# A change to a kernel

A Trainium2 kernel in raw Bass. Each change is traced through the code before it is run; then its result is given, and at the end why.

## The inputs

From the reference program:

~~~python
kernel_name = 'mk_gnn_resnorm_d2_gnn_r8_24be26'
~~~

The reference program's inputs, by name, type and shape:

~~~text
x: float32 [12500, 64]
src: int32 [212500]
dst: int32 [212500]
edge_attr_16: float32 [212500, 16]
L0_gnn_W1: float32 [144, 64]
L0_gnn_b1: float32 [64]
L0_gnn_W2: float32 [144, 64]
L0_gnn_b2: float32 [64]
L0_gnn_W3: float32 [144, 64]
L0_gnn_b3: float32 [64]
L1_gnn_W_edge: float32 [2, 64, 16]
L1_gnn_b_edge: float32 [2, 64]
L1_gnn_W_pre: float32 [2, 64, 192]
L1_gnn_b_pre: float32 [2, 64]
L1_gnn_W_post: float32 [2, 64, 1024]
L1_gnn_b_post: float32 [2, 64]
L1_gnn_W_lin: float32 [2, 64, 64]
L1_gnn_b_lin: float32 [2, 64]
L1_gnn_bn_gamma: float32 [2, 64]
L1_gnn_bn_beta: float32 [2, 64]
~~~

## The kernel

This version passes the check below. Parts that the changes do not touch are left out, as marked.

~~~python
from contextlib import ExitStack
import numpy as np
import concourse.bass as bass
from concourse import mybir
F32 = mybir.dt.float32
I32 = mybir.dt.int32
I16 = mybir.dt.int16
BF16 = mybir.dt.bfloat16
F16 = mybir.dt.float16
ALU = mybir.AluOpType
ACT = mybir.ActivationFunctionType
AX_X = mybir.AxisListType.X
N, E, D, FE = 12500, 212500, 64, 16
# ... lines 14 to 17 left out
NG = -(-E // (GE * SLOTS)) * SLOTS
# ... lines 19 to 24 left out
BLOCKS = -(-N // P)
# ... lines 26 to 30 left out
GC = 11
KINDS = "EPEP"
TURN = len(KINDS)
POS_P = [p for p in range(TURN) if KINDS[p] == "P"]
POS_E = [p for p in range(TURN) if KINDS[p] == "E"]
OF_E = slice(POS_E[0], None, 2)
OF_P = slice(POS_P[0], None, 2)
NQ = len(POS_E)
KT = 38
NGC = TURN * KT
NE = NQ * KT
GEC = GC * P
COLS = NGC * GC
# ... lines 44 to 57 left out
LAYERS = 2
def gate(eng):
    eng.nop(nofuse=True)
# ... lines 61 to 71 left out
        def sem(name):
            sems.append(nc.alloc_semaphore(name + tag))
            return sems[-1]
# ... lines 75 to 92 left out
        We, be, Wp, bp, Wo, bo, Wl, bl, bn_g, bn_b = (t[layer] for t in weights)
# ... lines 94 to 122 left out
        for to, of in self.loads:
# ... lines 124 to 167 left out
def prepare(chip, x_pad, src_cols, dst_pad, dst_cols, heads, col_ends, col_heads, firsts, slot_heads, flags, parts,
# ... lines 169 to 173 left out
    with ExitStack() as ctx:
        sb, ps, sem = chip.scope(ctx)
# ... lines 176 to 180 left out
        first = sb("first", [P, NG], I32)
# ... lines 182 to 200 left out
        counts_e = sb("counts_e", [1, NE])
        sums = sb("sums", [1, 4, NGC + 1])
        head = sb("head", [P, NE], I32)
# ... lines 204 to 229 left out
        s_kept = sem("s_kept")
# ... lines 231 to 243 left out
        dense = lambda t: groups(t[:, 0:COLS])[:, :, OF_E, :]
        @block.sync
        def _(sp):
# ... lines 247 to 270 left out
            for rows_of_it, tile in ((kept.ends, pna_ends), (kept.regs, pna_regs)):
                sp.dma_start(rows_of_it, tile[:, :, :]).then_inc(s_kept, 16)
            count = 32
            for layer, w in enumerate(ws):
                sp.wait_ge(steps[layer].s_done, 1)
                sp.wait_ge(steps[layer].s_one, 2)
                for rows_of_it, tile in zip(kept.weights[layer], w.tiles):
                    sp.dma_start(rows_of_it, tile.ap()).then_inc(s_kept, 16)
                    count += 16
            sp.wait_ge(s_kept, count)
# ... lines 281 to 301 left out
        def _(v):
# ... lines 303 to 313 left out
            v.memset(chip.lo[:, NE + 1, :], 0.0)
            v.memset(chip.code[:, 0, :], -1.0)
            v.memset(chip.code[:, NE + 1, :], -1.0)
# ... lines 317 to 356 left out
            then(v.tensor_tensor(within[:, :, :, :], dense(cur), dense(col_head), ALU.subtract))
# ... lines 358 to 362 left out
            tables = [t[:, 1:NE + 1, :].rearrange("p (h s) j -> p h s j", s=NQ) for t in (chip.lo, chip.code)]
            then(v.tensor_scalar(digit[:, 0], dense(src), 7, None, ALU.arith_shift_right))
            then(v.tensor_scalar(digit[:, 1], dense(src), P - 1, None, ALU.bitwise_and))
# ... lines 366 to 401 left out
            windows(chip.eregs, 0, counts_e[:, :], NE, chip.rare[:, 2:3])
# ... lines 403 to 409 left out
            of_group = first[:, :].unsqueeze(2).broadcast_to([P, NG, G])
# ... lines 411 to 439 left out
        def _(act):
# ... lines 441 to 443 left out
            act.dma_start(first[:, :], heads[0:1, :].broadcast_to([P, NG])).then_inc(s_nxt, 16)
# ... lines 445 to 477 left out
        before = load_entry(chip, eng, 1, entry, 0, NG * NP // P)
# ... lines 479 to 484 left out
        before = read(row + 1, 0, NGC * most)
# ... lines 486 to 528 left out
def conv_pass(chip, layer, table, src_cols, ea_cols, W, bias, out_rows, counted, degree_rows=None):
    nc = chip.nc
    acc, hs, adj = chip.acc, chip.hs, chip.adj
    first, last = layer == 0, layer == LAYERS
    hots = list(range(TURN)) if first else POS_P
    H = len(hots)
    nth = {pos: n for n, pos in enumerate(hots)}
    M = KC if first else D
    WINDOWS, BASE = (0 if first else 2), 4
    EM = NQ * GC
# ... lines 539 to 541 left out
    WIDE = PARTS + EA + 1 if first else PARTS
    with ExitStack() as ctx:
        sb, ps, sem = chip.scope(ctx)
        idx = sb("idx", [P, len(POS_P), GC], I32)
        data = sb("data", [P, len(POS_P), GC, WIDE], BF16)
# ... lines 547 to 551 left out
        if first:
# ... lines 553 to 570 left out
        if first:
# ... lines 572 to 575 left out
        p_end = ps("p_end", [P, CH])
        p_z = ps("p_z", [P, CH])
        p_part = ps("p_part", [P, CH])
        p_node = ps("p_node", [P, CH])
        s_idx = [sem(f"s_idx{p}") for p in range(len(POS_P))]
        s_row = [sem(f"s_row{p}") for p in range(len(POS_P))]
        s_w = sem("s_w")
        s_pick = sem("s_pick")
        s_hs = sem("s_hs")
        s_hot = sem("s_hot")
        s_part = sem("s_part")
        s_by_place = sem("s_by_place")
        s_by_feature = sem("s_by_feature")
        s_added = sem("s_added")
        s_hot_x = sem("s_hot_x")
        s_part_x = sem("s_part_x")
        s_added_x = sem("s_added_x")
        s_near = sem("s_near")
        s_idx_x = sem("s_idx_x")
        s_row_x = sem("s_row_x")
        s_ea_x = sem("s_ea_x")
        s_ea_step_x = sem("s_ea_step_x")
        s_code = sem("s_code")
        s_pair = sem("s_pair")
        s_count = sem("s_count")
        s_adj = sem("s_adj")
        s_adj_end = sem("s_adj_end")
        s_kept = sem("s_kept")
        s_load = [sem(f"s_load{i}") for i in (0, 1)]
        s_z = sem("s_z")
        s_zs = sem("s_zs")
        s_to_window = sem("s_to_window")
        s_dense = sem("s_dense")
        s_dense_added = sem("s_dense_added")
        s_far = sem("s_far")
        s_far_pair = sem("s_far_pair")
        s_far_count = sem("s_far_count")
        s_far_adj = sem("s_far_adj")
        s_far_z = sem("s_far_z")
        s_far_zs = sem("s_far_zs")
        s_far_dense = sem("s_far_dense")
        s_far_added = sem("s_far_added")
        s_sums_in = sem("s_sums_in")
        s_turned = sem("s_turned")
        s_h_t = sem("s_h_t")
        s_sums = sem("s_sums")
        s_part_s = sem("s_part_s")
        s_own = sem("s_own")
        s_conv = sem("s_conv")
        s_step = sem("s_step")
        s_h = sem("s_h")
        s_nodes = sem("s_nodes")
        s_out = sem("s_out")
        s_ea = [sem(f"s_ea{i}") for i in (0, 1)]
# ... lines 630 to 632 left out
        def seldom(eng, kind, body):
            total = eng.value_load(chip.rare[0:1, kind:kind + 1], min_val=0, max_val=NGC * BLOCKS * P)
            with eng.If(total > 0):
                with eng.Fori(0, KT) as k:
                    body(k)
        def further_windows_of(eng, body):
            seldom(eng, 0 if first else 1, lambda k: [repeats(
                eng, chip.cregs, WINDOWS, k * TURN + (pos + 1), lambda m, x, pos=pos: body(k, pos, m, x), NP // P)
                for pos in hots])
        def far_turns(eng, body):
            seldom(eng, 2, lambda k: [repeats(
                eng, chip.eregs, 0, k * NQ + (q + 1), lambda m, x, q=q: body(k, q, m, x), BLOCKS * P // WX + 1)
                for q in range(NQ)])
        done_with = lambda pos: [q for q, p in enumerate(POS_E) if p + 1 == pos]
        dense_before = lambda pos: sum(p + 1 < pos for p in POS_E)
        @block.sync
        def _(sp):
            def load_ea(k, n):
                sp.dma_start(ea[:, n % 2], ea_cols[:, bass.ds(k * (TURN * GC) + n * GC, GC), :])\
                  .then_inc(s_ea[n % 2], 16)
            def store(n):
                sp.wait_ge(s_h, n + 1)
                sp.wait_ge(s_out, n * 16 + 32)
# ... lines 656 to 668 stand in the diff
                sp.dma_start(adj[:, q % 2, :, :].rearrange("p h n -> p (h n)"),
                             counted[bass.ds(k * NQ + q, 1)].rearrange("a p n -> (a p) n")).then_inc(s_load[q % 2], 16)
            def further(k, pos, m, x):
                sp.wait_ge(s_added_x, x)
                gate(sp)
                sp.dma_start(rare_ea[:, :, :], ea_cols[:, bass.ds(k * (TURN * GC) + pos * GC, GC), :]).then_inc(s_ea_x, 16)
            if first:
                for n in (0, 1):
                    load_ea(0, n)
                further_windows_of(sp, further)
            else:
                sp.dma_start(hs[:, :, :], table.rearrange("(c p) f -> p c f", p=P)).then_inc(s_hs, 16)
            with sp.Fori(0, KT) as k:
                for pos in range(TURN):
                    if first:
                        sp.wait_ge(s_ea_step, k * (4 * TURN) + (4 * pos + 4))
                        gate(sp)
                        load_ea(k, pos + 2)
                    elif pos in POS_E:
# ... lines 688 to 700 stand in the diff
                pool.wait_ge(s_idx_x, x)
                gate(pool)
                for j in range(GC):
                    pool.indirect_dma_start(
                        out=rare_data[:, j, 0:PARTS], out_offset=None, in_=table[:, :],
                        in_offset=bass.IndirectOffsetOnAxis(ap=rare_idx[:, j:j + 1], axis=0),
                    ).then_inc(s_row_x, 16)
            further_windows_of(pool, further)
            with pool.Fori(0, KT) as k:
                for p, pos in enumerate(POS_P):
                    pool.wait_ge(s_idx[p], k + 1)
                    pool.wait_ge(s_part, k * H + (nth[pos] + 1))
                    gate(pool)
                    for j in range(GC):
                        pool.indirect_dma_start(
                            out=data[:, p, j, 0:PARTS], out_offset=None, in_=table[:, :],
                            in_offset=bass.IndirectOffsetOnAxis(ap=idx[:, p, j:j + 1], axis=0),
                        ).then_inc(s_row[p], 16)
        @block.tensor
        def _(pe):
            columns = lambda pos: slice(0, WIDE) if pos in POS_P else slice(PARTS, PARTS + EA)
            def rows_of_edges(pos, slot, j):
                return data[:, slot, j, :] if slot is not None else dense_ea[:, j, 0:EA]
            def products(pos, slot):
                par = nth[pos] % 2
# ... lines 726 to 729 left out
            def by_feature(n):
                to = lambda rows: p_node[0:rows, 2 * P:3 * P]
                if hots[n] not in POS_P:
                    return pe.matmul(to(EA), by_place[:, PARTS:PARTS + EA], chip.ident[:, :], start=True, stop=True)
                if first:
# ... lines 735 to 740 left out
            def further_products(pos):
                to = lambda rows: p_part[0:rows, 0:P]
                for j in range(GC):
                    if pos not in POS_P:
# ... lines 745 to 754 left out
                return with_ea(False, True) if pos in POS_P else mm
# ... lines 756 to 761 left out
                gate(pe)
            def far(k, q, m, x):
                for i in range(GC):
                    pe.wait_ge(s_far_pair, x * GC + (i + 1 - GC))
                    gate(pe)
                    pe.matmul(p_count[:, 0, 0, 0:BLOCKS * WX], far_low[:, :], far_high,
                              start=(i == 0), stop=(i == GC - 1)).then_inc(s_far_count, 1)
                pe.wait_ge(s_far_adj, x)
                gate(pe)
                for hi in range(BLOCKS):
                    mm = pe.matmul(p_z[0:WX, 0:PARTS], far_adj[:, hi, :], hs[:, hi, :],
                                   start=(hi == 0), stop=(hi == BLOCKS - 1))
                mm.then_inc(s_far_z, 1)
                pe.wait_ge(s_far_zs, x)
                gate(pe)
                for n in range(3):
                    mm = pe.matmul(p_node[0:D, 0:P], zs[0:WX, n * D:(n + 1) * D], chip.ident[0:WX, :],
                                   start=(n == 0), stop=(n == 2))
                mm.then_inc(s_far_dense, 1)
                pe.wait_ge(s_far_added, x + 1)
                gate(pe)
            def turn(k, pos):
                n = nth[pos]
# ... lines 785 to 791 stand in the diff
                n = nth[pos]
                if slot is not None:
                    pe.wait_ge(s_row[slot], k * (16 * GC) + 16 * GC)
                pe.wait_ge(s_hot, k * H + (H + n + 1))
# ... lines 796 to 802 stand in the diff
                        pe.wait_ge(s_pair, k * EM + (m + 1))
                        pe.wait_ge(s_adj, k * EM + (m + 1))
                        if i == 0:
                            pe.wait_ge(s_adj_end, k * (2 * NQ) + (2 * q + 1))
                        if i == SUB_B:
                            pe.wait_ge(s_adj_end, k * (2 * NQ) + (2 * q + 2))
                        gate(pe)
                        b = i % SUB_B
                        pe.matmul(p_end[:, b * (HI_B * WIN):(b + 1) * (HI_B * WIN)], low_hot[:, q % 2, i, :],
                                  high_hot[:, m % 2, SPLIT:], start=True, stop=True)
                        for a in range(2):
                            mm = pe.matmul(p_count[:, m % 2, a, 0:BANK], low_hot[:, q % 2, i, :],
                                           high_hot[:, m % 2, a * BANK:(a + 1) * BANK], start=True, stop=True)
                        mm.then_inc(s_count, 1)
                    if i == 0 and first:
                        pe.wait_ge(s_adj, k * EM + (q * GC + 2))
                        pe.wait_ge(s_adj_end, k * (2 * NQ) + (2 * q + 1))
                        gate(pe)
                    if i == 0 and not first:
                        pe.wait_ge(s_load[(q + 1) % 2], k * (8 * NQ) + 16 * ((q + 1) // 2 + 1 - q % 2))
                        gate(pe)
# ... lines 824 to 831 stand in the diff
                pe.wait_ge(s_to_window, k * NQ + (q + 1))
                pe.wait_ge(s_dense_added, k * NQ + (q + 1))
                pe.wait_ge(s_nodes, k + 1)
                pe.wait_ge(s_added, added)
                gate(pe)
                for n in range(3):
                    mm = pe.matmul(p_node[0:D, 0:P], zs[:, n * D:(n + 1) * D], to_window[:, :],
                                   start=(n == 0), stop=(n == 2))
                mm.then_inc(s_dense, 1)
            def convolve(n):
                for b in range(QUAD):
                    for m in range(3):
                        at = hs[:, bass.ds(n * QUAD + b, 1), m * D:(m + 1) * D].rearrange("p a f -> p (a f)")
                        mm = pe.matmul(p_z[0:D, b * P:(b + 1) * P], at, chip.identb[:, :], start=(m == 0), stop=(m == 2))
                mm.then_inc(s_turned, 1)
                pe.wait_ge(s_sums_in, n + 1)
                pe.wait_ge(s_part_s, n + 1)
                gate(pe)
                for b in range(QUAD):
                    mm = pe.matmul(p_part[:, b * (D + 1):(b + 1) * (D + 1)], sums[:, b * P:(b + 1) * P], wsum[:, :],
                                   start=True, stop=True)
                mm.then_inc(s_sums, 1)
                pe.wait_ge(s_h_t, n + 1)
                pe.wait_ge(s_conv, n + 1)
                gate(pe)
                for b in range(QUAD):
                    mm = pe.matmul(p_node[:, b * D:(b + 1) * D], h_t[:, b * P:(b + 1) * P], wa[:, :], start=True, stop=True)
                mm.then_inc(s_own, 1)
                pe.wait_ge(s_part_s, n + 2)
                gate(pe)
            pe.wait_ge(s_w, 16 * 6)
            pe.wait_ge(s_pick, 1)
            if not first:
                pe.wait_ge(s_hs, 16)
            further_windows_of(pe, further)
            far_turns(pe, far)
            with pe.Fori(0, KT) as k:
                for pos in range(TURN):
                    if pos in POS_P:
                        by_window(k, pos, POS_P.index(pos))
# ... lines 872 to 889 stand in the diff
            gate(pe)
            finished_quads(chip, pe, KT - 1, convolve)
        @block.scalar
        def _(act):
            for p, pos in enumerate(POS_P):
                nc.scalar.copy(idx[:, p, :], chip.src[:, pos * GC:(pos + 1) * GC]).then_inc(s_idx[p], 1)
            act.dma_start(wa[:, :], W[0:D, :]).then_inc(s_w, 16)
            act.dma_start(wsum[0:D, 0:D], W[D:2 * D, :]).then_inc(s_w, 16)
            for n in range(3):
                act.dma_start(wsum[D + n * FE:D + (n + 1) * FE, 0:D], W[2 * D:, :]).then_inc(s_w, 16)
            act.dma_start(wsum[KC - 1:KC, 0:D], bias.rearrange("(a f) -> a f", a=1)).then_inc(s_w, 16)
            nc.scalar.copy(wsum[:, D:], chip.ident[0:KC, KC - 1:KC]).then_inc(s_pick, 1)
            if degrees:
                degrees.scalar(nc, act)
            def evacuate(k, q):
                act.wait_ge(s_kept, k * (16 * NQ) + (16 * q + 16))
                for i in range(GC):
                    m = q * GC + i
                    act.wait_ge(s_count, k * EM + (m + 3))
# ... lines 909 to 914 stand in the diff
                act.wait_ge(s_by_feature, k * H + (n + 1))
                gate(act)
                cols = slice(0, WIDE) if pos in POS_P else slice(PARTS, PARTS + EA)
                nc.scalar.copy(by_place[:, cols], p_part[:, cols])\
                  .then_inc(s_by_place, 1)
            def copy_z(k, q):
                act.wait_ge(s_z, k * NQ + (q + 2))
                nc.scalar.copy(zs[:, :], p_z[:, 0:PARTS]).then_inc(s_zs, 1)
            def further(k, pos, m, x):
                act.wait_ge(s_added_x, x)
                gate(act)
                nc.scalar.copy(rare_idx[:, :], chip.src[:, bass.ds(k * (TURN * GC) + pos * GC, GC)]).then_inc(s_idx_x, 1)
            def far(k, q, m, x):
                act.wait_ge(s_far_count, x * GC)
                nc.scalar.copy(far_adj[:, :, :], p_count[:, 0, 0, 0:BLOCKS * WX].rearrange("p (h w) -> p h w", w=WX))\
                  .then_inc(s_far_adj, 1)
                act.wait_ge(s_far_z, x)
                nc.scalar.copy(zs[0:WX, :], p_z[0:WX, 0:PARTS]).then_inc(s_far_zs, 1)
            def stage(n):
                act.wait_ge(s_sums, n + 1)
                gate(act)
                nc.scalar.copy(sums[:, :], acc[0:KC, bass.ds(n * (QUAD * P), QUAD * P)]).then_inc(s_sums_in, 1)
                act.wait_ge(s_turned, n + 1)
# ... lines 938 to 940 left out
                nc.scalar.copy(part_s[:, :, :].rearrange("p b f -> p (b f)"), p_part[:, 0:QUAD * (D + 1)])\
                  .then_inc(s_part_s, 1)
            def nodes(k):
                def summed():
                    act.wait_ge(s_added, k * H + 1)
                    act.wait_ge(s_dense_added, k * NQ + 2)
                finished_quads(chip, act, k - 1, stage, summed)
            further_windows_of(act, further)
            far_turns(act, far)
            with act.Fori(0, KT) as k:
                for pos in range(TURN):
                    if pos in POS_P:
                        p = POS_P.index(pos)
                        act.wait_ge(s_row[p], k * (16 * GC) + 16 * GC)
                        gate(act)
                        nc.scalar.copy(idx[:, p, :], chip.src[:, bass.ds(k * (TURN * GC) + (TURN + pos) * GC, GC)])\
                          .then_inc(s_idx[p], 1)
                        copy_places(k, pos)
                        if pos == POS_P[-1]:
                            nodes(k)
                    else:
                        q = POS_E.index(pos)
                        if first:
# ... lines 964 to 971 stand in the diff
                return k * TURN + (hots[n] + 2) if n < H else k * TURN + (TURN + hots[n - H] + 2)
            def build_hot(k, n):
                places = chip.place[:, bass.ds(place_of(k, n), 1), :].rearrange("p a j -> p (a j)")
                return v.tensor_tensor(hot[:, n % 2], chip.ramp16[:, :].unsqueeze(1).broadcast_to([P, GC, P]),
                                       places.unsqueeze(2).broadcast_to([P, GC, P]), ALU.is_equal)
            def build_beyond(m):
                for j in range(GC):
                    ins = v.tensor_scalar(rare_hot[:, j, :], chip.ramp16[:, :], near[:, j:j + 1],
                                          chip.shifts[:, bass.ds(m, 1)], ALU.subtract, ALU.is_equal)
                return ins
            def split_in_three(of, to, s, count):
                part = lambda m: to[:, :, m * FE:(m + 1) * FE]
                v.tensor_copy(part(0), of).then_inc(s, 1)
                v.wait_ge(s, count + 1)
                v.tensor_tensor(of, of, part(0), ALU.subtract).then_inc(s, 1)
                v.wait_ge(s, count + 2)
                v.tensor_copy(part(1), of).then_inc(s, 1)
                v.wait_ge(s, count + 3)
                v.tensor_tensor(part(2), of, part(1), ALU.subtract).then_inc(s, 1)
            def split_ea(k, n):
                b, pos = n % 2, hots[n % H]
                to = data[:, POS_P.index(pos), :, PARTS:] if pos in POS_P else dense_ea
                v.wait_ge(s_ea[b], k * (16 * TURN // 2) + 16 * (n // 2 + 1))
                split_in_three(ea[:, b], to, s_ea_step, k * (4 * TURN) + 4 * n)
            def prepare_hot(k, n, begun=True):
                if begun:
                    v.wait_ge(s_part, k * H + (H + n - 1))
                if first:
                    split_ea(k, n)
                build_hot(k, n).then_inc(s_hot, 1)
# ... lines 1002 to 1004 left out
            def finish(k, pos):
                n = nth[pos]
                base = v.value_load(chip.cregs[0:1, BASE, bass.ds(k * TURN + (pos + 1), 1)], min_val=0, max_val=N)
                rows, at = (slice(0, M), M) if pos in POS_P else (slice(D, KC), EA)
                to = acc[rows, window(base, 0)]
                v.wait_ge(s_by_feature, k * H + (n + 2))
                v.wait_ge(s_added, k * H + (n + 1))
                v.wait_ge(s_dense_added, k * NQ + (dense_before(pos + 1) + 1))
                v.tensor_tensor(to, to, p_node[0:at, 2 * P:3 * P], ALU.add).then_inc(s_added, 1)
            def further(k, pos, m, x):
                rows, at = (slice(0, M), M) if pos in POS_P else (slice(D, KC), EA)
                base = v.value_load(chip.cregs[0:1, BASE, bass.ds(k * TURN + (pos + 1), 1)], min_val=0, max_val=N)
                to = acc[rows, window(base, m)]
                if first:
                    v.wait_ge(s_ea_x, x * 16)
                    split_in_three(rare_ea[:, :, :], rare_data[:, :, PARTS:], s_ea_step_x, x * 4 - 4)
                v.tensor_copy(near[:, :].unsqueeze(1), chip.place[:, bass.ds(k * TURN + (pos + 2), 1), :]).then_inc(s_near, 1)
                v.wait_ge(s_near, x)
                if first:
                    v.wait_ge(s_ea_step_x, x * 4)
                build_beyond(m).then_inc(s_hot_x, 1)
                v.wait_ge(s_part_x, x)
                v.tensor_tensor(to, to, p_part[0:at, 0:P], ALU.add).then_inc(s_added_x, 1)
                v.wait_ge(s_added_x, x + 1)
            def pair(k, q, i):
                m = q * GC + i
                if i == 0:
                    at = bass.ds(k * NQ + (q + 1), 1)
                    gate(v)
                    digits = chip.lo[:, at, :].rearrange("p a j -> p (a j)")
                    v.tensor_copy(code[:, q % 2, :].unsqueeze(1), chip.code[:, at, :]).then_inc(s_code, 1)
                    v.tensor_tensor(low_hot[:, q % 2], chip.ramp16[:, :].unsqueeze(1).broadcast_to([P, GC, P]),
                                    digits.unsqueeze(2).broadcast_to([P, GC, P]), ALU.is_equal)
                    v.wait_ge(s_code, k * NQ + (q + 1))
                v.wait_ge(s_count, k * EM + (m + 1))
                v.tensor_scalar(high_hot[:, m % 2, :], chip.iota16[:, :], code[:, q % 2, i:i + 1], None, ALU.is_equal)\
                 .then_inc(s_pair, 1)
            def evacuate_end(k, q, part):
                i, n = (0, SUB_B) if part == 0 else (SUB_B, GC - SUB_B)
                v.wait_ge(s_count, k * EM + (q * GC + i + n + 2))
                if part == 0:
                    v.wait_ge(s_kept, k * (16 * NQ) + (16 * q + 16))
                to = adj[:, q % 2, 2 * HI_A:, i * WIN:(i + n) * WIN].rearrange("p h (s w) -> p s h w", w=WIN)
                v.tensor_copy(to, p_end[:, 0:n * HI_B * WIN].rearrange("p (s h w) -> p s h w", s=n, w=WIN))\
                 .then_inc(s_adj_end, 1)
            def place_slots(k, q):
                v.tensor_scalar(to_window[:, :], chip.ramp[:, :], chip.slots[:, bass.ds(k * NQ + q, 1)], None,
                                ALU.is_equal).then_inc(s_to_window, 1)
            def finish_dense(k, q, added):
                base = v.value_load(chip.eregs[0:1, 2, bass.ds(k * NQ + q, 1)], min_val=0, max_val=N)
                to = lambda m: acc[0:D, window(base, m, WX)]
                v.wait_ge(s_dense, k * NQ + (q + 1))
                v.wait_ge(s_added, added)
                v.wait_ge(s_dense_added, k * NQ + (q + 1))
                v.tensor_tensor(to(0), to(0), p_node[0:D, 0:P], ALU.add).then_inc(s_dense_added, 1)
            def far_windows(k, q, m, x):
                entry = k * NQ + (q + 1)
                base = v.value_load(chip.eregs[0:1, 2, bass.ds(entry, 1)], min_val=0, max_val=N)
                to = acc[0:D, window(base, m - 1, WX)]
                col = lambda n: far[:, n, :]
                step = lambda n: v.wait_ge(s_far, x * 6 + (n - 6))
                gate(v)
                v.tensor_scalar(col(0).unsqueeze(1), chip.place[:, bass.ds(k * TURN + (POS_E[q] + 2), 1), :],
                                chip.shifts[:, bass.ds((m - 1) >> 5, 1)],
                                chip.near_shifts[:, bass.ds((m - 1) & 31, 1)], ALU.add, ALU.add).then_inc(s_far, 1)
                v.tensor_scalar(col(1).unsqueeze(1), chip.code[:, bass.ds(entry, 1), :], -float(WX),
                                float(1 - WX), ALU.mult, ALU.add)
                v.tensor_copy(col(5).unsqueeze(1), chip.lo[:, bass.ds(entry, 1), :])
                step(1)
# ... lines 1074 to 1103 left out
                    v.wait_ge(s_step, n + 1)
                    gate(v)
                    v.tensor_tensor(to, conv[:, :, :], part_s[:, :, 0:D], ALU.add).then_inc(s_conv, 1)
                    v.wait_ge(s_conv, n + 2)
                    v.memset(scratch[:, 0:1], 0.0).then_inc(s_h, 1)
                    return
                v.wait_ge(s_step, n * 4 + 1)
                v.tensor_tensor(conv[:, :, :], conv[:, :, :], part_s[:, :, 0:D], ALU.add).then_inc(s_conv, 1)
                v.wait_ge(s_conv, n + 2)
                gate(v)
                v.tensor_scalar(part(0), conv[:, :, :], 0.0, None, ALU.max).then_inc(s_step, 1)
                v.wait_ge(s_step, n * 4 + 2)
                gate(v)
                v.scalar_tensor_tensor(out=conv[:, :, :], in0=conv[:, :, :], scalar=0.0, in1=part(0),
                                       op0=ALU.max, op1=ALU.subtract).then_inc(s_step, 1)
                v.wait_ge(s_step, n * 4 + 3)
                gate(v)
                v.tensor_copy(part(1), conv[:, :, :]).then_inc(s_step, 1)
                v.wait_ge(s_step, n * 4 + 4)
                gate(v)
                v.tensor_tensor(part(2), conv[:, :, :], part(1), ALU.subtract).then_inc(s_h, 1)
            def nodes(k):
                finished_quads(chip, v, k - 1, rows)
                v.memset(scratch[:, 1:2], 0.0).then_inc(s_nodes, 1)
            begun = ((s_hot, H), (s_count, 2), (s_adj, 2), (s_adj_end, 1), (s_dense_added, 1), (s_added_x, 1),
                     (s_far_added, 1), (s_sums, 1), (s_part_s, 1), (s_conv, 1), (s_out, 32), (s_nodes, 1), (s_z, 1),
                     (s_kept, 32), (s_load[1], 16), (s_part, H))
            for n, (s, count) in enumerate(begun):
                v.memset(scratch[:, n + 2:n + 3], 0.0).then_inc(s, count)
            if first:
                v.memset(data[:, :, :, WIDE - 2:], 1.0)
                v.memset(dense_ea[:, :, EA - 1:EA], 1.0)
                v.memset(rare_data[:, :, WIDE - 2:], 1.0)
                v.memset(adj[:, 1], 0.0)
                v.memset(adj[:, 0, :, GC * WIN:], 0.0)
            v.memset(scratch[:, 0:1], 0.0).then_inc(s_by_feature, 1)
            v.memset(by_place[:, :], 0.0).then_inc(s_by_place, 1)
            for n in (0, 1):
                prepare_hot(0, n, False)
            if first:
                for i in (0, 1):
                    pair(0, 0, i)
            v.memset(acc[0:M, :], 0.0).then_inc(s_added, 1)
            v.wait_ge(s_added, 1)
            if degrees:
                degrees.vector(v)
            further_windows_of(v, further)
            far_turns(v, far_windows)
            with v.Fori(0, KT) as k:
                for pos in range(TURN):
                    if pos in POS_P:
# ... lines 1155 to 1175 stand in the diff
                                    evacuate_end(k, q, 0)
# ... lines 1177 to 1182 stand in the diff
def pipeline(eng, *stages):
    deep = max(lag for lag, _ in stages)
    start = deep + 2
    pairs = (NCH - start) // 2
    def turn(t):
        for lag, body in stages:
            if 0 <= t - lag < NCH:
                body(t - lag, (t - lag) % 2, (t - lag) // 2)
    for t in range(start):
        turn(t)
    with eng.Fori(0, pairs) as k:
        for t in (start, start + 1):
            for lag, body in stages:
                c = t - lag
                body(k * 2 + c, c % 2, k + c // 2)
    for t in range(start + 2 * pairs, NCH + deep):
        turn(t)
def reused(eng, sem, c):
    if not isinstance(c, int):
        eng.wait_ge(sem, c - 1)
    elif c >= 2:
        eng.wait_ge(sem, c - 1)
def stored(eng, sem, c, n):
# ... lines 1206 to 1213 left out
def residual_norm(chip, a, b_rows, out_rows, w=None, q_rows=None, a_rows=None):
# ... lines 1215 to 1217 left out
    with ExitStack() as ctx:
        sb, ps, sem = chip.scope(ctx)
# ... lines 1220 to 1281 left out
        def _(pe):
            def turn(c, i, n):
                pe.wait_ge(s_in, c + 1)
                reused(pe, s_xt, c)
                gate(pe)
                for m in range(B):
                    t = pe.transpose(p_x[:, i, m * P:(m + 1) * P], x_in[:, i, m, :], chip.ident[:, :])
                t.then_inc(s_turn, 1)
# ... lines 1290 to 1297 left out
            if w:
                pipeline(pe, (0, turn), (1, multiply))
# ... lines 1300 to 1351 left out
def pna_pass(chip, w, q_rows, src_cols, ea_blocks, flags):
    nc = chip.nc
    acc = chip.acc2
    with ExitStack() as ctx:
        sb, ps, sem = chip.scope(ctx)
# ... lines 1357 to 1386 left out
        s_part = sem("s_part")
        s_added = sem("s_added")
# ... lines 1389 to 1432 left out
        def _(pe):
# ... lines 1434 to 1457 left out
            def sum_stage(e, slot, turn=None):
# ... lines 1459 to 1461 left out
                pe.wait_ge(s_added, e + 1)
                gate(pe)
                sums(0, slot, par)
                if turn:
                    turn()
                pe.wait_ge(s_bcopy, e + 2)
                gate(pe)
                maxima(0, par).then_inc(s_part, 1)
# ... lines 1470 to 1477 left out
            def body(k, r, has_next):
# ... lines 1479 to 1481 left out
                def turn():
                    pe.wait_ge(s_split, i + 1)
                    gate(pe)
                    for j in range(G):
                        m = pe.transpose(p_turn[:, j * P:(j + 1) * P],
                                         t3[:, r, j, 0:2, :].rearrange("p b f -> p (b f)"), chip.ident[:, :])
                    m.then_inc(s_turn, 1)
                sum_stage(i, (r + SLOTS - 1) % SLOTS, turn)
# ... lines 1490 to 1520 left out
        def _(v):
# ... lines 1522 to 1530 left out
            def finish(e, par):
                base = load_entry(chip, v, 2, e, 0, N)
                v.wait_ge(s_part, e + 1)
                v.wait_ge(s_added, e + 1)
                add(base, 0, 0).then_inc(s_added, 1)
                def more(n, x):
                    v.wait_ge(s_added, e + 2)
                    gate(v)
                    v.tensor_copy(near[:, :].unsqueeze(1), chip.ends[:, bass.ds(e, 1), :]).then_inc(s_near, 1)
                    v.wait_ge(s_near, x)
                    build_beyond(chip, v, hot[:, par], near, n).then_inc(s_hot_x, 1)
                    v.wait_ge(s_part_x, x)
                    add(base, n, 1).then_inc(s_added_x, 1)
                    v.wait_ge(s_added_x, x + 1)
                further_windows(chip, v, e, more)
            def body(k, r, has_next):
# ... lines 1547 to 1555 left out
                finish(i, (r + 1) % 2)
            for n, (s, count) in enumerate(((s_t, SLOTS), (s_bcopy, 1), (s_added_x, 1))):
                v.memset(scratch[:, n:n + 1], 0.0).then_inc(s, count)
# ... lines 1559 to 1562 left out
            v.memset(acc[:, :, :], 0.0).then_inc(s_added, 1)
# ... lines 1564 to 1566 left out
            finish(NG, 1)
def pna_nodes(chip, w, x_rows, rows):
# ... lines 1569 to 1572 left out
    with ExitStack() as ctx:
        sb, ps, sem = chip.scope(ctx)
# ... lines 1575 to 1597 left out
        names = "turn xt p pn mom sq dv var sd xc hasp cp stats post zz zsum y eps".split()
# ... lines 1599 to 1601 left out
        def _(sp):
            def load(c, i, n):
                reused(sp, s["turn"], c)
# ... lines 1605 to 1621 left out
        def _(pe):
            def turn(c, i, n):
                pe.wait_ge(s_x[i], n * 16 + 16)
                reused(pe, s["xt"], c)
                gate(pe)
                for b in range(B):
                    t = pe.transpose(p_x[:, i, b * P:(b + 1) * P], xin[:, i, b, :], chip.ident[:, :])
                t.then_inc(s["turn"], 1)
# ... lines 1630 to 1645 left out
            pipeline(pe, (2, node_part), (1, turn), (4, post))
        @block.scalar
        def _(act):
# ... lines 1649 to 1652 left out
            def features(c, i, n):
                act.wait_ge(s["turn"], c + 1)
# ... lines 1655 to 1728 left out
        sb, ps, sem = chip.scope(ctx)
# ... lines 1730 to 1834 left out
def load_shared(chip, ws, kept):
    nc = chip.nc
    with ExitStack() as ctx:
        sb, ps, sem = chip.scope(ctx)
        s_kept = sem("s_kept")
        block = ctx.enter_context(nc.Block())
        @block.sync
        def _(sp):
            count = 0
            for w, held in zip(ws, kept.weights):
                for tile, rows in zip(w.tiles, held):
                    sp.dma_start(tile.ap(), rows).then_inc(s_kept, 16)
                    count += 16
            for tile, rows in ((chip.ends, kept.ends), (chip.regs, kept.regs)):
                sp.dma_start(tile[:, :, :], rows).then_inc(s_kept, 16)
                count += 16
            sp.wait_ge(s_kept, count)
# ... lines 1852 to 1861 left out
def gnn(nc, x_pad, src_cols, dst_pad, dst_cols, heads, col_ends, col_heads, firsts, slot_heads, ea_cols, ea_blocks,
# ... lines 1863 to 1866 left out
    hs = [nc.dram_tensor(f"h{n}_parts", [HB * P, PARTS], BF16, kind="Internal").ap() for n in range(3)]
# ... lines 1868 to 1871 left out
    counted = nc.dram_tensor("counted", [NE, P, BLOCKS * P], BF16, kind="Internal").ap()
    kept = Kept(nc)
    with ExitStack() as ctx:
        sb, ps, sem = chip.scope(ctx)
# ... lines 1876 to 1879 left out
        with ExitStack() as l0:
# ... lines 1881 to 1887 left out
            chip.lo = sb("lo", [P, NE + 2, GC], F16)
            chip.code = sb("code", [P, NE + 2, GC], F16)
            chip.slots = sb("slots", [P, NE + 1])
            chip.cregs = sb("cregs", [1, 5, NGC + 1], I32)
            chip.eregs = sb("eregs", [1, 3, NE + 1], I32)
# ... lines 1893 to 1897 left out
            chip.adj = sb("adj", [P, 2, BLOCKS, P], BF16)
            conv_pass(chip, 0, hs[0], src_cols, ea_cols, W1, b1, hs[1], counted)
            conv_pass(chip, 1, hs[1], src_cols, ea_cols, W2, b2, hs[2], counted, degree_rows=rows)
            conv_pass(chip, 2, hs[2], src_cols, ea_cols, W3, b3, h3, counted)
        sb, ps, sem = chip.scope(ctx)
# ... lines 1903 to 1923 left out
def kernel(**inputs):
# ... lines 1925 to 1942 left out
    e_heads = ends[:, OF_E, :, 0].reshape(NE, GC)
# ... lines 1944 to 1966 left out
~~~

## The check

Each version is built for the chip and then run in the instruction-level simulator with its race detector on. The run must end, and the outputs must be finite and agree with the reference within bounds. A version can fail by a data race, a semaphore race, a deadlock, NaN or inf, wrong values, a read of memory that it has not written, or a refusal by the build. The simulator fills memory that was never written with NaN and refuses most reads of bytes that still belong to an earlier tile.

## Change 1, to the kernel above

~~~diff
--- before.py
+++ after.py
@@ -656,13 +656,6 @@
                 gate(sp)
                 sp.dma_start(out_rows[bass.ds(n * (QUAD * P), QUAD * P), :].rearrange("(c p) f -> p c f", p=P),
                              out[:, bass.ds((n & 1) * QUAD, QUAD), :]).then_inc(s_out, 16)
-            def keep(k, q):
-                sp.wait_ge(s_adj, k * EM + (q * GC + GC + 2))
-                gate(sp)
-                sp.wait_ge(s_adj_end, k * (2 * NQ) + (2 * q + 3))
-                gate(sp)
-                sp.dma_start(counted[bass.ds(k * NQ + q, 1)].rearrange("a p n -> (a p) n"),
-                             adj[:, q % 2, :, :].rearrange("p h n -> p (h n)")).then_inc(s_kept, 16)
             def bring(k, q):
                 sp.wait_ge(s_z, k * NQ + (q + 1))
                 gate(sp)
@@ -688,13 +681,8 @@
                         bring(k, POS_E.index(pos))
                     if pos == POS_P[-1]:
                         finished_quads(chip, sp, k - 1, store)
-                    if first:
-                        for q in done_with(pos):
-                            keep(k, q)
             finished_quads(chip, sp, KT - 1, store)
             sp.wait_ge(s_out, 32 + 16 * QUADS)
-            if first:
-                sp.wait_ge(s_kept, 32 + 16 * NE)
         @block.gpsimd
         def _(pool):
             def further(k, pos, m, x):
@@ -785,7 +773,7 @@
                 pe.wait_ge(s_by_place, k * H + (n + 2))
                 pe.wait_ge(s_added, k * H + (n + 1))
                 pe.wait_ge(s_dense_added, k * NQ + (dense_before(pos + 1) + 1))
-                pe.wait_ge(s_nodes, k + (1 + (pos >= POS_P[-1])))
+                pe.wait_ge(s_nodes, k + 1)
                 gate(pe)
                 by_feature(n).then_inc(s_by_feature, 1)
             def by_window(k, pos, slot):
@@ -796,7 +784,7 @@
                 pe.wait_ge(s_by_place, k * H + (n + 1))
                 gate(pe)
                 products(pos, slot).then_inc(s_part, 1)
-            def dense(k, q, count=True, between=None):
+            def dense(k, q, count=True, between={}):
                 for i in range(GC):
                     m = q * GC + i
                     if count and first:
@@ -824,8 +812,8 @@
                     for hi in range(i * BLOCKS // GC, (i + 1) * BLOCKS // GC):
                         mm = pe.matmul(p_z[:, 0:PARTS], adj[:, (q + 1) % 2, hi, :], hs[:, hi, :],
                                        start=(hi == 0), stop=(hi == BLOCKS - 1))
-                    if between and i == 1:
-                        between()
+                    if i in between:
+                        between[i]()
                 mm.then_inc(s_z, 1)
             def scatter(k, q, added):
                 pe.wait_ge(s_zs, k * NQ + (q + 1))
@@ -872,18 +860,20 @@
                         for q in done_with(pos):
                             scatter(k, q, k * H + (nth[pos] + 1))
                         def banks_read():
-                            pe.wait_ge(s_by_place, k * H + (nth[pos] + 2))
-                            pe.wait_ge(s_dense_added, k * NQ + (NQ + 1))
+                            pe.wait_ge(s_added, k * H + (nth[pos] + 2))
                             gate(pe)
                         if pos == POS_P[-1]:
+                            turn(k, pos)
                             finished_quads(chip, pe, k - 1, convolve, banks_read)
-                            turn(k, pos)
                     else:
-                        if pos - 1 in POS_P:
-                            turn(k, pos - 1)
                         if first:
                             by_window(k, pos, None)
-                        dense(k, POS_E.index(pos), between=(lambda pos=pos: turn(k, pos)) if first else None)
+                        between = {}
+                        if pos - 1 in POS_P:
+                            between[0 if first else 1] = lambda pos=pos: turn(k, pos - 1)
+                        if first:
+                            between[3] = lambda pos=pos: turn(k, pos)
+                        dense(k, POS_E.index(pos), between=between)
             dense(KT, 0, count=False)
             scatter(KT, 0, KT * H + 1)
             pe.wait_ge(s_dense_added, KT * NQ + 2)
@@ -909,6 +899,13 @@
                     to = adj[:, q % 2, 0:2 * HI_A, i * WIN:(i + 1) * WIN].rearrange("p (a h) w -> p a h w", a=2)
                     nc.scalar.copy(to, p_count[:, m % 2, :, 0:BANK].rearrange("p a (h w) -> p a h w", w=WIN))\
                       .then_inc(s_adj, 1)
+            def keep(k, q):
+                act.wait_ge(s_adj, k * EM + (q * GC + GC + 2))
+                gate(act)
+                act.wait_ge(s_adj_end, k * (2 * NQ) + (2 * q + 3))
+                gate(act)
+                act.dma_start(counted[bass.ds(k * NQ + q, 1)].rearrange("a p n -> (a p) n"),
+                              adj[:, q % 2, :, :].rearrange("p h n -> p (h n)")).then_inc(s_kept, 16)
             def copy_places(k, pos):
                 n = nth[pos]
                 act.wait_ge(s_part, k * H + (H + n + 1))
@@ -964,8 +961,12 @@
                             copy_places(k, pos)
                             evacuate(k, q)
                         copy_z(k, q)
+                        if first:
+                            keep(k, q)
             copy_z(KT, 0)
             nodes(KT)
+            if first:
+                act.wait_ge(s_kept, 32 + 16 * NE)
         @block.vector
         def _(v):
             def place_of(k, n):
@@ -1155,21 +1156,21 @@
                         if first:
                             for i in (0, 1):
                                 pair(k, (pos + 1) // 2, i)
-                        prepare_hot(k, nth[pos] + 2)
                         for q in done_with(pos):
                             finish_dense(k, q, k * H + (nth[pos] + 1))
                         if pos == POS_P[-1]:
+                            finish(k, pos)
                             nodes(k)
-                            finish(k, pos)
+                        prepare_hot(k, nth[pos] + 2)
                     else:
                         q = POS_E.index(pos)
-                        if pos - 1 in POS_P:
-                            finish(k, pos - 1)
                         if first:
                             prepare_hot(k, nth[pos] + 2)
                             for i in range(2, GC):
                                 pair(k, q, i)
-                                if i == 3:
+                                if i == 2 and pos - 1 in POS_P:
+                                    finish(k, pos - 1)
+                                if i == 5:
                                     finish(k, pos)
                                     place_slots(k, q)
                                 if i == SUB_B:
@@ -1177,6 +1178,8 @@
                             evacuate_end(k, q, 1)
                         else:
                             place_slots(k, q)
+                            if pos - 1 in POS_P:
+                                finish(k, pos - 1)
             place_slots(KT, 0)
             finish_dense(KT, 0, KT * H + 1)
             nodes(KT)
~~~

### Trace

1. Hunks in order.
- SP loses `keep` (adj to `counted`, `s_kept`), its call and the closing `s_kept` wait.
- `turn` waits `s_nodes` at `k + 1` for every pos.
- `dense` takes a dict `between`, called after the z matmuls of step i.
- In `banks_read`, one `s_added` wait replaces `s_by_place` and `s_dense_added`.
- On PE, `turn(k, 3)` comes before the quads. `turn(k, 1)` moves inside `dense` (i=0 if first, else 1), and the E turns move to i=3.
- ACT gains `keep`, its calls and the last `s_kept` wait.
- On Vector, `prepare_hot` moves to the end of P positions, `finish(k, 3)` goes before `nodes(k)`, and `finish(k, 1)` and `finish` of the E positions move within the pair loop.

2. Constants. "EPEP" gives POS_E=[0,2], POS_P=[1,3], NQ=2, GC=11, EM=22. In the first layer H=4 and nth[pos]=pos. In later layers H=2, nth[1]=0, nth[3]=1. Starting values: `s_added` 1, `s_by_feature` 1, `s_by_place` 1, `s_dense_added` 1, `s_nodes` 1, `s_count` 2, `s_adj` 2, `s_adj_end` 1, `s_kept` 32, `s_part` H, `s_hot` H, `s_z` 1.

3. Does `keep` on ACT block something it depends on? ACT at an E position runs `copy_places`, `evacuate`, `copy_z`, `keep`. Its `s_adj` target k*22+q*11+13 is 2 plus all 11 evacuations of (k,q), already issued by ACT itself. Its `s_adj_end` target 4k+2q+3 needs both `evacuate_end` parts. Part 1 needs `s_count` k*22+q*11+13, which is all of PE's counts; `copy_z` already waited for the whole of `dense(k, q)`. On Vector, what stands before part 1 is `prepare_hot`, the pairs, `finish`, `place_slots` and part 0. `finish(k, 0)` needs `turn(k, 0)`, which needs `copy_places(k, 0)`, earlier on ACT. Nothing there needs ACT after `keep`.

4. Buffer reuse. `evacuate(k, q)` waits `s_kept` 32k+16q+16. With index x=2k+q that is 32 plus 16 for each of x-1 keeps, so keep x-2, on the same half of adj, must be complete. At k=0 q=0 it asks 16 and has 32; k=0 q=1 asks 32; k=1 q=0 asks 48, keep 0. Vector's part 0 waits the same value. The last ACT wait, 32+16*76, covers all NE=76 keeps, so `counted` is complete before ACT leaves the block.

5. Can keep x-1, in flight on the same semaphore, meet the wait meant for keep x-2? The Trainium skill's DMA page warns that two DMAs sharing one semaphore can fill each other's count. Keep x-1 is issued before `evacuate(x)` waits, and `evacuate(x-1)` only required keep x-3. So both may be in flight on the chip. In the version before, SP could also issue keep x-1 before that wait, since its two gates named only adj's completion. The detector's view of this pair is therefore unchanged: same two DMAs, one queue, same thresholds. It stays a residual risk, not a new one.

6. First layer, deadlock around `turn(k, 1)` at i=0 of `dense(k, 1)`. PE runs `by_window(k, 2)` first; it waits `s_by_place` 4k+3, which is `copy_places(k, 1)`. That needs `s_by_feature` 4k+2, which is `turn(k, 0)`, done. It also needs `s_hot` 4k+7, built at Vector pos 0. Then i=0 counts m=11, and the pairs 0 and 1 come from Vector pos 1. `turn(k, 1)` needs `s_added` 4k+2 (`finish(k, 0)`) and `s_dense_added` 2k+2 (`finish_dense(k, 0)`), both earlier on Vector.
Vector `prepare_hot(k, 4)` needs `s_part` 4k+7, which `by_window(k, 2)` gives. Pair i=2 needs `s_count` k*22+14, meaning 12 counts: i=0 done. Then `finish(k, 1)` waits `s_by_feature` 4k+3 from this turn. The order holds.

7. ACT at pos 2: `copy_places(k, 2)` waits `s_by_feature` 4k+3, now from within `dense`. Could PE need `evacuate(k, 1)` before it? At i=0 PE needs `s_adj` up to k*22+13, satisfied by q=0's eleven evacuations. So i=0 and its turn proceed, then ACT moves, and i=2 gets its evacuation 0. At i=3, `turn(k, 2)` needs `copy_places(k, 2)` (4k+4) and `finish(k, 1)` (4k+3), both reached. Vector reaches `finish(k, 2)` after pair 5, which needs counts through i=3, issued before that turn. Part 0's `s_count` wait needs only counts before i=SUB_B, and no finish that precedes it needs a later turn. The chain closes for pos 0 likewise.

8. Later layers. PE at pos 2 runs `turn(k, 1)` after z step i=1, needing `copy_places(k, 1)`, `s_added` 2k+1 and `s_dense_added` 2k+2. Vector ran `finish_dense(k, 0)` at pos 1, fed by `scatter(k, 0)`. Then `place_slots(k, 1)` and `finish(k, 1)`, waiting 2k+2. `scatter(k, 1, 2k+2)` needs that finish. `prepare_hot(k, 2)` needs `s_part` 2k+3 from `by_window(k, 1)`. No cycle. `to_window` is rewritten only after the `s_dense` wait of the previous `finish_dense`.

9. Position 3, with p_node as one bank. `turn(k, 3)` needs `s_dense_added` 2k+3, given by `finish_dense(k, 1)`, which Vector issues before `finish(k, 3)`. `s_nodes` at k+1 means `nodes(k-1)` is over, so the old quad reads of p_node are done. The old k+2 would now deadlock, and it was lowered. `banks_read` asks `s_added` k*H+nth+2: 4k+5 or 2k+3, which is `finish(k, 3)`. Thus `convolve` writes p_node after Vector's read of columns 2P:3P. The dropped waits are both in `turn(k, 3)`, ahead in PE order: `s_by_place` k*H+n+2 and `s_dense_added` 2k+3. So p_part is copied out before `convolve` overwrites it.

10. After the quads, the next p_node writes are `turn(k+1, ...)` and `scatter(k+1, 0)`, both on `s_nodes` k+2, after Vector's rows. If no quad is finished, `turn` still waits for `s_added`.

11. p_z: turns between z matmuls write p_node, another bank, so the open group keeps its bits. `copy_z` is followed by `scatter`, which waits `s_zs` before any later p_z write.

12. acc: `finish(k, 3)` now may run beside ACT's `stage` reading finished quads of k-1. `summed` waits `s_added` k*H+1 and `s_dense_added` 2k+2, all contributions up to turn k-1. The finished columns should then lie below the windows of turn k; `finish_dense(k, 1)` already had that freedom. `finished_quads` itself is left out, so the boundary rests on unseen lines.

13. `prepare_hot` moves. Hot order n=2,3,4,5 is kept, so `s_ea_step` counts hold. `prepare_hot(k, 5)` after `nodes(k)` feeds `by_window(k+1, 1)`, which PE reaches after its quads; SP issues `load_ea(k, 5)` before its stores. `hot[:, n % 2]` and the `data` columns are protected by the unchanged `s_part` wait.

14. Ends: `dense(KT, 0, count=False)` gets the empty dict, never mutated. `scatter(KT, 0)` asks `s_nodes` KT+1 and `s_added` KT*H+1, both reached. Lambdas bind pos by default arguments. A DMA from ACT between SBUF and DRAM is HWDGE and legal.

15. Weighing: no certain fault appears. The riskiest new access is `convolve` writing p_node right after `finish(k, 3)`, closed by `pe.wait_ge(s_added, k * H + (nth[pos] + 2))`. Left over are the acc boundary and the shared `s_kept`. The forecast is a pass.

Verdict before the run: it passes the check (chance of passing: 84 in 100).

### Result

The version failed with a semaphore race.

~~~text
SemaphoreRace: Activation (I-19160) waits for semaphore $125 s_kept_6 >= 48, which can be met by Activation (I-3489) (incremented it to 48) and also by Activation (I-3580) (incremented it to 64): on hardware the wait may pass after either.
~~~

## Trying a fix

`evacuate(1, 0)` on Activation waits for `s_kept` at 32 + 16 = 48: Vector's 32 plus 16 from `keep(0, 0)`. `keep(0, 1)`, which would bring 64, is already issued, and neither its gates (`s_adj`, `s_adj_end`) nor `evacuate(0, 1)`, which asks only 32, show that `keep(0, 0)` has landed. Its increments can fill the count. Step 5 saw both copies in flight but wrongly called the detector's view unchanged. Moving `keep` to Activation set this off: on SP, `load_ea` transfers stood between the copies, and Vector waited for them before `s_adj_end`; likely that gave the order. Vector's `s_kept` wait has the same weakness. A repair can order each copy's increments after the previous copy's; waiting inside `keep` covers both readers and leaves all thresholds alone.

~~~diff
--- before.py
+++ after.py
@@ -901,4 +901,6 @@
                       .then_inc(s_adj, 1)
             def keep(k, q):
+                act.wait_ge(s_kept, k * (16 * NQ) + (16 * q + 32))
+                gate(act)
                 act.wait_ge(s_adj, k * EM + (q * GC + GC + 2))
                 gate(act)
~~~

Before copy x = 2k + q, the new wait asks 32 + 16x, exactly the starting value and all earlier copies. Copy 0 asks 32 and copy 1 asks 48, so the increment to 64 follows the one to 48. The wait adds no cycle, since an issued copy needs nothing more from Activation. The last wait still asks 32 + 16 * NE. The remaining risk is another fault hidden behind this one, in the moved turns or in `finished_quads`. Chance of passing: 85 in 100.

The patched version passed the check.

The run confirms that ordering each copy after the previous one satisfies the check; the patched version was not run on a chip. It cures the fault but adds more order than the halves of `adj` need: consecutive copies no longer overlap, and Activation stands at the new wait. The try's "Vector waited for them before `s_adj_end`" holds for `load_ea(0, 4)`; Vector reads `load_ea(0, 5)` later, at position 3.

## Why change 1 failed

An increment that a wait did not count, but that can fill its count, is safe only when it is ordered after the wait or after the increments that the wait counted. The Trainium skill's DMA page gives the reason: each engine of a DMA adds its own share, so two DMAs in flight on one semaphore can fill each other's count.

Before the change, `load_ea(0, 4)` stood behind `keep(0, 0)` on SP's queue. Vector's `split_ea` waited for it through `s_ea` before the `s_adj_end` increments that release `keep(0, 1)`. Completion increments are strongly ordered on each engine, so this likely showed that the first copy had landed before the second was issued. Activation's queue has no such load between the two.

On a chip, some engines' increments from `keep(0, 1)` can stand in for missing ones from `keep(0, 0)`, and `evacuate` then overwrites `adj` while it is still being read (not run).

The trace in hindsight. Step 5 found the pair and dismissed it: "The detector's view of this pair is therefore unchanged: same two DMAs, one queue, same thresholds." It compared only the gates inside `keep` and leaned on the version before. It never asked what else SP's queue carried between the two copies, or who waited for it.

Step 4 is false too: "so keep x-2, on the same half of adj, must be complete". The count can be made of parts of keep x-2 and keep x-1, as the page cited in step 5 warns. Step 15 then ranked the shared `s_kept` as left over, although by step 5's own facts both DMAs can be in flight. The patched version makes step 4's conclusion true. The deadlock counts in steps 3 and 6 recount correctly.

To carry over. When a DMA moves to another engine's queue, list the later DMAs on the old queue whose semaphores ordered its completion before a wait. If two DMAs on one semaphore can then be in flight at an intermediate threshold, give each buffer slot its own semaphore, or wait for the earlier DMA before issuing the next.
